# Graph network: masked attention with LayerNorm, gated steps, graph convolution layers

A Trainium2 kernel in raw Bass, and a series of changes to it. Each change is traced through the code, then its result is given.

The kernel runs three layer functions over groups of two batches, with D = 128 and N = 256, so a group is four 128-row tiles, 512 columns in all. Each function supplies one program per engine, and `weave` interleaves the three programs on each engine's queue. In the attention layer slot s starts group s and finishes earlier groups at lags of 1 to 6, in a loop unrolled by `U` = 8. Matmul operands are split into a high F32R part and a low remainder, PSUM banks hold the products, and SBUF halves are chosen by group parity. Counting semaphores, compared with counts taken from the group number, order accesses between engines and dependent steps on one engine.

## The inputs

The reference program's inputs, by name, type and shape:

~~~text
x: float32 [64, 256, 128]
adj: float32 [256, 256]
L0_gnn_q: float32 [128, 128]
L0_gnn_k: float32 [128, 128]
L0_gnn_v: float32 [128, 128]
L1_gnn_w3_w: float32 [128, 256]
L1_gnn_w3_b: float32 [128]
L1_gnn_u3_w: float32 [128, 128]
L1_gnn_u3_b: float32 [128]
L1_gnn_w4_w: float32 [128, 256]
L1_gnn_w4_b: float32 [128]
L1_gnn_w5_w: float32 [128, 256]
L1_gnn_w5_b: float32 [128]
L1_gnn_u5_w: float32 [128, 128]
L1_gnn_u5_b: float32 [128]
L2_gnn_weight_1: float32 [128, 128, 7]
L3_gnn_psi_w: float32 [128, 128]
L3_gnn_psi_b: float32 [128]
L3_gnn_phi1_w: float32 [256, 128]
L3_gnn_phi1_b: float32 [128]
L3_gnn_phi2_w: float32 [128, 128]
L3_gnn_phi2_b: float32 [128]
~~~

## The kernel

This version passes the check below. Parts that the changes do not touch are left out, as marked.

~~~python
from contextlib import ExitStack
import concourse.bass as bass
from concourse import mybir
ALU = mybir.AluOpType
ACT = mybir.ActivationFunctionType
F32 = mybir.dt.float32
F32R = mybir.dt.float32r
EPS = 1e-5
def wait_count(eng, sem, count):
    if not isinstance(count, int) or count > 0:
        eng.wait_ge(sem, count)
def weave(first, second, behind):
    at = None
    for s in first:
        if at is None and s >= behind[0]:
            at = next(second)
        while at is not None and at < len(behind) and behind[at] <= s:
            at = next(second)
        yield s
    yield from second
def adj_resnorm_d4_kernel(nc, t, out):
    BATCHES, N, D = t["x"].shape
    assert D == 128 and N == 256
    KC = N // 128
    GB = 2
    TILES = GB * KC
    COLS = GB * N
    GROUPS = BATCHES // GB
    STEPS = 5
    SCORE = 1.0 / (8.0 * float(D) ** 0.5)
    x_view = t["x"].rearrange("b (c p) d -> p (b c) d", p=128)
    out_view = out.rearrange("b (c p) d -> p (b c) d", p=128)
    with ExitStack() as top:
        def keep(name, shape, dt=F32):
            return top.enter_context(nc.sbuf_tensor(name, shape, dt))
        psum = top.enter_context(nc.psum_tensor("psum", [128, 8, 512], F32))
        x1_dram = nc.dram_tensor("x1_dram", [GROUPS, 128, COLS], F32, kind="Internal").ap()
        h_dram = nc.dram_tensor("h_dram", [GROUPS, 128, COLS], F32, kind="Internal").ap()
# ... lines 39 to 71 left out
                def _(sp):
                    both = weave(attention["sync"](sp), gated["sync"](sp), [31])
                    for _ in weave(both, conv["sync"](sp), [150, 150, 159, 162]):
                        pass
                @block.gpsimd
                def _(pool):
                    both = weave(attention["gpsimd"](pool), gated["gpsimd"](pool), [31, 32, 33, 34])
                    for _ in weave(both, conv["gpsimd"](pool), [155, 159, 162]):
                        pass
                @block.tensor
                def _(pe):
                    both = weave(attention["tensor"](pe), gated["tensor"](pe), [31, 32, 33, 34])
                    for _ in weave(both, conv["tensor"](pe), [154, 158, 162]):
                        pass
                @block.scalar
                def _(act):
                    both = weave(attention["scalar"](act), gated["scalar"](act), [31, 32, 33, 34])
                    for _ in weave(both, conv["scalar"](act), [154, 156, 158, 160, 162]):
                        pass
                @block.vector
                def _(dve):
                    both = weave(attention["vector"](dve), gated["vector"](dve), [31.5, 32.5, 33.5, 34.5])
                    for _ in weave(both, conv["vector"](dve), [154, 158, 162]):
                        pass
def attention_layer(nc, t, psum, env, ctx):
    KC, N, D, GB, TILES, COLS, GROUPS = (env[k] for k in ("KC", "N", "D", "GB", "TILES", "COLS", "GROUPS"))
    x1_dram, ident, adj_t, v, x_view, SCORE = (
        env[k] for k in ("x1_dram", "ident", "adj_t", "v", "x_view", "SCORE"))
    adj_n, adj_t_hi, adj_sq_hi, bias_cols, ones = (
        env[k] for k in ("adj_n", "adj_t_hi", "adj_sq_hi", "bias_cols", "ones"))
    wg_hi, wg_lo, ug_hi, ug_lo, psi_row = (env[k] for k in ("wg_hi", "wg_lo", "ug_hi", "ug_lo", "psi_row"))
    wc_hi, wc_lo, phi1m_hi, phi1m_lo, phi1x_hi, phi1x_lo = (
        env[k] for k in ("wc_hi", "wc_lo", "phi1m_hi", "phi1m_lo", "phi1x_hi", "phi1x_lo"))
    U, R = 8, 4
    LAG_S, LAG_MASK, LAG_OUT, LAG_COMBINE, LAG_NORM, LAG_STORE = 1, 2, 3, 4, 5, 6
    PEELED = 1
    def sb(name, shape, dt=F32):
        return ctx.enter_context(nc.sbuf_tensor(name, shape, dt))
    def sem(name):
        return ctx.enter_context(nc.semaphore(name))
    x_in = sb("x_in", [128, U, TILES, D])
    x_t = sb("x_t", [128, 2, COLS])
    xt_hi = sb("xt_hi", [128, 2, COLS], F32R)
    xt_lo = sb("xt_lo", [128, 2, COLS], F32R)
    p_hi = sb("p_hi", [128, 2, COLS], F32R)
    p_lo = sb("p_lo", [128, 2, COLS], F32R)
    qk_hi = sb("qk_hi", [128, D], F32R)
    qk_lo = sb("qk_lo", [128, D], F32R)
    shift = sb("shift", [128, 2, TILES])
    HALF = TILES // 2
    xv = sb("xv", [128, R, TILES, 132])
    cap = sb("cap", [128, 2 * COLS])
    e = sb("e", [128, R, TILES, N])
    y = sb("y", [128, R, TILES, D])
    x1 = sb("x1", [128, 2, TILES, D])
    den = sb("den", [128, 2, TILES])
    stats = sb("stats", [128, 2, TILES, 6])
    mv = sb("mv", [128, 2, TILES, 2])
    scaled = sb("scaled", [128, 2, TILES])
    zeros, eps = sb("zeros", [128, TILES]), sb("eps", [128, TILES])
    scaled_done = sem("scaled_done")
    rstd = sb("rstd", [128, 2, TILES])
    var_eps = sb("var_eps", [128, 2, TILES])
    minus_half = sb("minus_half", [128, TILES])
    half_set, var_done = sem("half_set"), sem("var_done")
    idle = sb("idle", [128, COLS], mybir.dt.bfloat16)
    idle_set = sem("idle_set")
    q_in, k_in = sb("q_in", [128, D]), sb("k_in", [128, D])
    qk_t = sb("qk_t", [128, 2, D])
    w_in = sb("w_in", [128, 3, 2 * D])
    u_in = sb("u_in", [128, 2, D])
    w_sum = sb("w_sum", [128, 3, D])
    w_dif = sb("w_dif", [128, D])
    conv_in = sb("conv_in", [128, D * 7])
    wcat = sb("wcat", [128, 4, D])
    phi1m = sb("phi1m", [128, D])
    phi1x = sb("phi1x", [128, D])
    row_in = sb("row_in", [128, 1, D])
    row_hi = sb("row_hi", [128, 1, D], F32R)
    B_XT, B_P, B_XV, B_S, B_O = 0, 1, 3, 4, 6
# ... lines 152 to 168 left out
    B_QKT, B_QK, B_ADJ, B_U, B_W = 4, 5, 6, 7, 2
    def run(eng, slot, lags, between=None, second=None):
        for s in range(PEELED * U):
            slot(s // U, s % U)
            if second is not None:
                second(s // U, s % U)
            if between is not None:
                between(s)
        with eng.Fori(PEELED, GROUPS // U - 1) as it:
            for u in range(U):
                slot(it, u)
                if second is not None:
                    second(it, u)
        for s in range(GROUPS - U, GROUPS + lags):
            slot(s // U, s % U)
            if second is not None:
                yield s - 0.5
                second(s // U, s % U)
            yield s
    def live(it, u, lag):
        return not isinstance(it, int) or 0 <= it * U + u - lag < GROUPS
    def sync(sp):
        def slot(it, u):
# ... lines 192 to 195 left out
            if live(it, u, LAG_STORE):
# ... lines 197 to 199 left out
                sp.dma_start(x1_dram[bass.ds(n, 1), :, :].rearrange("o p c -> (o p) c"),
                             x1[:, q, :, :].rearrange("p i d -> p (i d)")).then_inc(x1_out[q], 16)
            if isinstance(it, int) and s == 0:
                sp.dma_start(adj_n[:, :, :], t["adj"].rearrange("(c p) m -> p c m", p=128)).then_inc(adj_loaded, 16)
# ... lines 204 to 216 left out
                sp.dma_start(env["psi"][:, :], t["L3_gnn_psi_w"]).then_inc(rest_loaded, 16)
                sp.dma_start(phi1m[:, :], t["L3_gnn_phi1_w"][0:D, :]).then_inc(phi1m_loaded, 16)
                sp.dma_start(env["phi2_b"][:, :], t["L3_gnn_phi2_b"].rearrange("(o d) -> o d", o=1).broadcast_to([128, D]))\
                  .then_inc(rest_loaded, 16)
                sp.dma_start(phi1x[:, :], t["L3_gnn_phi1_w"][D:2 * D, :]).then_inc(phi1m_loaded, 16)
                sp.dma_start(env["phi2"][:, :], t["L3_gnn_phi2_w"]).then_inc(rest_loaded, 16)
                sp.dma_start(bias_cols[:, 5:6], t["L3_gnn_phi1_b"].rearrange("(p o) -> p o", o=1)).then_inc(rest_loaded, 16)
        yield from run(sp, slot, LAG_STORE)
        sp.wait_ge(rest_loaded, 16 * 4)
        for q in range(2):
            sp.wait_ge(x1_out[q], 16 * GROUPS // 2)
    def gpsimd(pool):
        pool.memset(ident[:, :], 0.0).then_inc(ident_zero, 1)
        pool.wait_ge(ident_zero, 1)
        pool.affine_select(out=ident[:, :], in_=ident[:, :], compare_op=ALU.not_equal, fill=1.0, base=0,
                           pattern=[[-1, 128]], channel_multiplier=1).then_inc(ident_done, 1)
        pool.memset(row_in[:, :, :], 0.0).then_inc(rows_clear, 1)
        pool.memset(xv[:, :, :, D:D + 1], 1.0).then_inc(ones_set, 1)
        pool.memset(zeros[:, :], 0.0)
        pool.memset(eps[:, :], EPS)
        pool.memset(minus_half[:, :], -0.5).then_inc(half_set, 1)
        pool.memset(ones[:, :].bitcast(F32), 1.0)
        pool.wait_ge(half_set, 1)
        def prepare(s):
            if s == 0:
                pool.wait_ge(w_loaded, 16 * 10)
                for i, src in enumerate((1, 2, 0)):
                    op = pool.tensor_tensor(w_sum[:, i, :], w_in[:, src, 0:D], w_in[:, src, D:2 * D], ALU.add)
                op.then_inc(w_summed, 1)
                pool.wait_ge(w_summed, 1)
                pool.tensor_tensor(w_dif[:, :], w_sum[:, 2, :], w_sum[:, 0, :], ALU.subtract).then_inc(w_ready, 1)
                pool.tensor_tensor(bias_cols[:, 6:8], bias_cols[:, 0:2], bias_cols[:, 3:4].broadcast_to([128, 2]), ALU.add)
                pool.tensor_tensor(bias_cols[:, 8:9], bias_cols[:, 2:3], bias_cols[:, 4:5], ALU.add)
            if s == 1:
                pool.wait_ge(adj_loaded, 16)
                pool.tensor_tensor(adj_sq_hi[:, :, :], adj_n[:, :, :], adj_n[:, :, :], ALU.mult)
            if s == 2:
                pool.wait_ge(conv_loaded, 16)
# ... lines 255 to 267 left out
            if s == 4:
                pool.wait_ge(wc_hi_done, 3)
                pool.tensor_tensor(wc_lo[:, :, :], wcat[:, :, :], wc_hi[:, :, :].bitcast(F32), ALU.subtract)
            if s == 5:
                pool.tensor_tensor(phi1m_lo[:, :], phi1m[:, :], phi1m_hi[:, :].bitcast(F32), ALU.subtract)
                pool.tensor_tensor(phi1x_lo[:, :], phi1x[:, :], phi1x_hi[:, :].bitcast(F32), ALU.subtract)
            if s == 6:
                wide = [128, TILES, D]
                pool.wait_ge(row_hi_done, 1)
                pool.tensor_tensor(psi_row[:, :, :], row_in[:, :, :].broadcast_to(wide),
                                   row_hi[:, :, :].bitcast(F32).broadcast_to(wide), ALU.subtract).then_inc(row_lo_done, 1)
                pool.wait_ge(row_lo_done, 1)
                pool.tensor_copy(psi_row[0:1, :, :], row_hi[0:1, :, :].bitcast(F32).broadcast_to([1, TILES, D]))
        def slot(it, u):
            s = it * U + u
            if live(it, u, 0):
                pool.wait_ge(xt_done, s + 1)
                wait_count(pool, s_mm, s - 1)
            if live(it, u, LAG_NORM):
                n, q = s - LAG_NORM, (u - LAG_NORM) % 2
                pool.wait_ge(rstd_done, n + 1)
                wait_count(pool, x1_half_done, n - 1)
                pool.tensor_tensor(scaled[:, q, :], mv[:, q, :, 0], rstd[:, q, :], ALU.mult).then_inc(scaled_done, 1)
                pool.wait_ge(scaled_done, n + 1)
                pool.tensor_tensor(shift[:, q, :], zeros[:, :], scaled[:, q, :], ALU.subtract).then_inc(shift_done, 1)
            if live(it, u, 0):
                pool.tensor_copy(xt_hi[:, u % 2, :], x_t[:, u % 2, :]).then_inc(xt_hi_done, 1)
            if live(it, u, LAG_MASK):
                n, r = s - LAG_MASK, (u - LAG_MASK) % R
                pool.wait_ge(exp_done, n + 1)
                if isinstance(it, int) and n == 0:
                    pool.wait_ge(adj_t_done, 1)
                eb = e[:, r, :, :].rearrange("p (b k) n -> p b (k n)", b=GB)
                mask = adj_t[:, :, :].rearrange("p (o k) n -> p o (k n)", o=1).broadcast_to([128, GB, KC * N])
                pool.tensor_tensor(eb, eb, mask, ALU.mult).then_inc(e_done, 1)
            if live(it, u, LAG_COMBINE):
                n, q = s - LAG_COMBINE, (u - LAG_COMBINE) % 2
                pool.wait_ge(mv_done, n + 1)
                wait_count(pool, x1_done, n - 1)
                wait_count(pool, x1_half_done, n - 1)
                pool.tensor_tensor(var_eps[:, q, :], mv[:, q, :, 1], eps[:, :], ALU.add).then_inc(var_done, 1)
                pool.wait_ge(var_done, n + 1)
                pool.tensor_tensor(rstd[:, q, :], var_eps[:, q, :], minus_half[:, :], ALU.pow).then_inc(rstd_done, 1)
        yield from run(pool, slot, LAG_NORM, prepare)
    def tensor(pe):
        def slot(it, u):
            s = it * U + u
            if live(it, u, 0):
                pe.wait_ge(x_loaded[u], (it + 1) * 16)
                wait_count(pe, xt_lo_done, s)
                for i in range(TILES):
                    mm = pe.transpose(psum[:, B_XT, i * 128:(i + 1) * 128], x_in[:, u, i, :], ident[:, :])
                mm.then_inc(xt_mm, 1)
            if live(it, u, LAG_OUT):
                n, r = s - LAG_OUT, (u - LAG_OUT) % R
                pe.wait_ge(e_done, n + 1)
                pe.wait_ge(xv_done, n + 1)
                if isinstance(it, int) and n == 0:
                    pe.wait_ge(ones_set, 1)
                wait_count(pe, y_done, n)
# ... lines 328 to 334 left out
            if live(it, u, LAG_S):
# ... lines 336 to 338 left out
                for b in range(GB):
                    for k in range(KC):
# ... lines 341 to 345 left out
                        mm = pe.matmul(dst, xt_hi[:, q, tile], p_lo[:, q, cols], start=False, stop=True)
                mm.then_inc(s_mm, 1)
            if live(it, u, 0):
                pe.wait_ge(xt_done, s + 1)
# ... lines 350 to 355 left out
                mm.then_inc(xv_mm, 1)
                pe.wait_ge(xt_lo_done, s + 1)
                if isinstance(it, int) and s == 0:
                    pe.wait_ge(qk_done, 1)
                pe.matmul(psum[:, B_P, :], qk_hi[:, :], xt_hi[:, u % 2, :], start=True, stop=False)
                pe.matmul(psum[:, B_P, :], qk_lo[:, :], xt_hi[:, u % 2, :], start=False, stop=False)
                pe.matmul(psum[:, B_P, :], qk_hi[:, :], xt_lo[:, u % 2, :], start=False, stop=True).then_inc(p_mm, 1)
        def weights(s):
            if s != 1:
                return
            pe.wait_ge(w_ready, 1)
            for i in range(2):
                pe.transpose(psum[:, B_U, i * D:(i + 1) * D], u_in[:, i, :], ident[:, :])
            for i, w in enumerate((w_sum[:, 0, :], w_sum[:, 1, :], w_dif[:, :])):
                mm = pe.transpose(psum[:, B_W, i * D:(i + 1) * D], w, ident[:, :])
            mm.then_inc(w_turned, 1)
# ... lines 372 to 387 left out
    def scalar(act):
        def slot(it, u):
            s = it * U + u
            if live(it, u, LAG_S):
                n, q = s - LAG_S, (u - LAG_S) % 2
                act.wait_ge(p_mm, n + 1)
                wait_count(act, s_mm, n - 1)
                act.copy(p_hi[:, q, :], psum[:, B_P, :]).then_inc(p_hi_done, 1)
            if live(it, u, 0):
                act.wait_ge(xt_mm, s + 1)
                wait_count(act, xv_mm, s - 1)
                act.copy(x_t[:, u % 2, :], psum[:, B_XT, :]).then_inc(xt_done, 1)
            if live(it, u, LAG_MASK):
                n, r = s - LAG_MASK, (u - LAG_MASK) % R
# ... lines 402 to 405 left out
            if live(it, u, LAG_NORM):
                n, q = s - LAG_NORM, (u - LAG_NORM) % 2
                act.wait_ge(shift_done, n + 1)
                if not isinstance(it, int):
                    act.wait_ge(x1_out[q], it * (16 * U // 2) + 16 * ((u - LAG_NORM) // 2))
                elif n >= 2:
                    act.wait_ge(x1_out[q], 16 * (n // 2))
# ... lines 413 to 416 left out
            if live(it, u, LAG_S):
                n = s - LAG_S
                act.wait_ge(s_mm, n + 1)
                wait_count(act, exp_done, n)
                act.activation(cap[:, :], psum[:, B_S:B_S + GB, :].rearrange("p b n -> p (b n)"), ACT.Tanh,
# ... lines 422 to 428 left out
        act.dma_start(v[:, :], t["L0_gnn_v"]).then_inc(v_loaded, 16)
        yield from run(act, slot, LAG_NORM)
    def vector(dve):
        def slot(it, u):
            s = it * U + u
            if live(it, u, LAG_COMBINE):
                dve.wait_ge(stats_done, s - LAG_COMBINE + 1)
                wait_count(dve, shift_done, s - LAG_COMBINE - 1)
                wait_count(dve, x1_done, s - LAG_COMBINE - 1)
            if live(it, u, LAG_S):
                n, q = s - LAG_S, (u - LAG_S) % 2
                dve.wait_ge(p_hi_done, n + 1)
                wait_count(dve, s_mm, n - 1)
                dve.tensor_tensor(p_lo[:, q, :], psum[:, B_P, :], p_hi[:, q, :].bitcast(F32),
                                  ALU.subtract).then_inc(p_lo_done, 1)
            if live(it, u, LAG_COMBINE):
                n, q = s - LAG_COMBINE, (u - LAG_COMBINE) % 2
                for i in range(TILES):
                    op = dve.bn_aggr(mv[:, q, i, 0:2], stats[:, q, i, :])
                op.then_inc(mv_done, 1)
            if live(it, u, 0):
                dve.wait_ge(xt_hi_done, s + 1)
                wait_count(dve, s_mm, s - 1)
                dve.tensor_tensor(xt_lo[:, u % 2, :], psum[:, B_XT, :], xt_hi[:, u % 2, :].bitcast(F32),
                                  ALU.subtract).then_inc(xt_lo_done, 1)
            if live(it, u, LAG_OUT):
                n, r, q = s - LAG_OUT, (u - LAG_OUT) % R, (u - LAG_OUT) % 2
                dve.wait_ge(o_mm, n + 1)
                sums = psum[:, B_O:B_O + GB, :].rearrange("p b (c n) -> p (b c) n", c=KC)
                wait_count(dve, x1_half_done, n - 3)
                dve.reciprocal(den[:, q, :], sums[:, :, D]).then_inc(den_done, 1)
                dve.wait_ge(den_done, n + 1)
                for i in range(TILES):
                    op = dve.scalar_tensor_tensor(out=y[:, r, i, :], in0=sums[:, i, 0:D], scalar=den[:, q, i:i + 1],
                                                  in1=x_in[:, (u - LAG_OUT) % U, i, :], op0=ALU.mult, op1=ALU.add)
                op.then_inc(y_done, 1)
            if live(it, u, LAG_OUT):
                dve.wait_ge(y_done, n + 1)
                for i in range(TILES):
                    op = dve.bn_stats(stats[:, q, i, :], y[:, r, i, :])
                op.then_inc(stats_done, 1)
        def normalise(it, u):
            s = it * U + u
            if live(it, u, LAG_NORM):
                n, q = s - LAG_NORM, (u - LAG_NORM) % 2
                dve.wait_ge(rstd_done, n + 1)
                if not isinstance(it, int):
                    dve.wait_ge(x1_out[q], it * (16 * U // 2) + 16 * ((u - LAG_NORM) // 2))
                elif n >= 2:
                    dve.wait_ge(x1_out[q], 16 * (n // 2))
                for i in range(HALF):
                    op = dve.tensor_scalar(x1[:, q, i, :], y[:, (u - LAG_NORM) % R, i, :], mv[:, q, i, 0:1], rstd[:, q, i:i + 1],
                                           ALU.subtract, ALU.mult)
                op.then_inc(x1_done, 1)
        dve.memset(idle[:, :], 0.0).then_inc(idle_set, 1)
        dve.wait_ge(qk_turned, 1)
        dve.tensor_copy(qk_t[:, :, :], psum[:, B_QKT, 0:2 * D].rearrange("p (k n) -> p k n", k=2)).then_inc(qk_t_done, 1)
        dve.wait_ge(qk_mm, 1)
        dve.tensor_copy(qk_hi[:, :], psum[:, B_QK, 0:D]).then_inc(qk_hi_done, 1)
        dve.wait_ge(qk_hi_done, 1)
        dve.tensor_tensor(qk_lo[:, :], psum[:, B_QK, 0:D], qk_hi[:, :].bitcast(F32), ALU.subtract).then_inc(qk_done, 1)
        dve.wait_ge(adj_turned, 1)
        dve.tensor_copy(adj_t[:, :, :], psum[:, B_ADJ, :].rearrange("p (k n) -> p k n", k=KC)).then_inc(adj_t_done, 1)
        dve.tensor_copy(adj_t_hi[:, :, :], psum[:, B_ADJ, :].rearrange("p (k n) -> p k n", k=KC))
        def weights(s):
            if s != 1:
                return
            dve.wait_ge(w_turned, 1)
            dve.tensor_copy(ug_hi[:, :, :], psum[:, B_U, 0:2 * D].rearrange("p (k n) -> p k n", k=2)).then_inc(w_hi_done, 1)
            dve.tensor_copy(wg_hi[:, :, :], psum[:, B_W, 0:3 * D].rearrange("p (k n) -> p k n", k=3)).then_inc(w_hi_done, 1)
            dve.wait_ge(w_hi_done, 2)
            dve.tensor_tensor(ug_lo[:, :, :], psum[:, B_U, 0:2 * D].rearrange("p (k n) -> p k n", k=2),
                              ug_hi[:, :, :].bitcast(F32), ALU.subtract)
            dve.tensor_tensor(wg_lo[:, :, :], psum[:, B_W, 0:3 * D].rearrange("p (k n) -> p k n", k=3),
                              wg_hi[:, :, :].bitcast(F32), ALU.subtract)
# ... lines 504 to 508 left out
def gated_layer(nc, psum, env, ctx):
    KC, N, D, GB, TILES, COLS, GROUPS, STEPS = (env[k] for k in ("KC", "N", "D", "GB", "TILES", "COLS", "GROUPS", "STEPS"))
# ... lines 511 to 514 left out
    B_R_COL, B_Z, B_C = bias[:, 6:7], bias[:, 7:8], bias[:, 8:9]
    G = 8
    SETS = GROUPS // G
    SET_SLOTS = STEPS * G
    SLOTS = SETS * SET_SLOTS
    def sb(name, shape, dt=F32):
        return ctx.enter_context(nc.sbuf_tensor(name, shape, dt))
    def sem(name):
        return ctx.enter_context(nc.semaphore(name))
# ... lines 524 to 535 left out
    B_HN, B_M, B_R, B_GATE = 0, 1, 2, 4
    B_CAND = (3, 6)
# ... lines 538 to 545 left out
    def run(eng, slot, lags):
        for g in range(G):
            yield g
            slot(0, g, 0)
        with eng.Fori(G, SET_SLOTS, G) as base:
            for g in range(G):
                slot(base, g, None)
        with eng.Fori(1, SETS - 1) as k:
            for g in range(G):
                slot(k * SET_SLOTS, g, k)
            with eng.Fori(G, SET_SLOTS, G) as step:
                for g in range(G):
                    slot(k * SET_SLOTS + step, g, None)
        last = (SETS - 1) * SET_SLOTS
        for g in range(G):
            slot(last, g, SETS - 1)
        with eng.Fori(last + G, SLOTS - G, G) as base:
            for g in range(G):
                slot(base, g, None)
        for s in range(SLOTS - G, SLOTS + lags):
            slot(s // G * G, s % G, None)
            yield s
    def live(base, g, lag):
        return not isinstance(base, int) or 0 <= base + g - lag < SLOTS
    earlier = {}
    def sync(sp):
        def load(g, k):
            sp.dma_start(x1[:, g, :, :].rearrange("p i d -> p (i d)"),
                         x1_dram[bass.ds(k * G + g, 1), :, :].rearrange("o p c -> (o p) c")).then_inc(x1_loaded[g], 16)
        def store(g, k):
            sp.wait_ge(h_done, k * SET_SLOTS + (SET_SLOTS - G + g + 1))
            sp.dma_start(h_dram[bass.ds(k * G + g, 1), :, :].rearrange("o p c -> (o p) c"), h[:, g, :])\
              .then_inc(h_out[g], 16)
# ... lines 579 to 598 left out
    def gpsimd(pool):
        def slot(base, g, k):
# ... lines 601 to 604 left out
            if live(base, g, 3):
# ... lines 606 to 608 left out
                pool.tensor_tensor(rh_lo[:, q, :], rh[:, q, :], rh_hi[:, q, :].bitcast(F32),
                                   ALU.subtract).then_inc(rh_lo_done, 1)
            if live(base, g, 1):
                q = (g - 1) % 2
                pool.tensor_copy(h_hi[:, q, :], h[:, (g - 1) % G, :]).then_inc(h_hi_done, 1)
                pool.wait_ge(h_hi_done, s)
                pool.tensor_tensor(h_lo[:, q, :], h[:, (g - 1) % G, :], h_hi[:, q, :].bitcast(F32),
                                   ALU.subtract).then_inc(h_lo_done, 1)
        yield from run(pool, slot, 3)
    def tensor(pe):
# ... lines 619 to 685 left out
    def scalar(act):
        def slot(base, g, k):
            s = base + g
            if live(base, g, 0):
                act.wait_ge(hn_mm, s + 1)
                wait_count(act, m_mm, s - 1)
                if k is not None:
                    if not (isinstance(k, int) and k == 0):
                        act.wait_ge(h_out[g], k * 16)
                    act.copy(h[:, g, :], psum[:, B_HN, :])
                    act.copy(hn_hi[:, g % 2, :, :], x1[:, g, :, :]).then_inc(hn_hi_done, 1)
                else:
                    act.copy(hn_hi[:, g % 2, :, :].rearrange("p i d -> p (i d)"), psum[:, B_HN, :]).then_inc(hn_hi_done, 1)
# ... lines 699 to 720 left out
    def vector(dve):
        def slot(base, g, k):
            s = base + g
            hg, cb = h[:, (g - 4) % G, :], psum[:, B_CAND[(g - 4) % 2], :]
            if live(base, g, 4):
                dve.wait_ge(c_done, s - 3)
                dve.tensor_tensor(cb, cb, hg, ALU.subtract).then_inc(dif_done, 1)
            if live(base, g, 0):
                dve.wait_ge(hn_hi_done, s + 1)
                src = x1[:, g, :, :].rearrange("p i d -> p (i d)") if k is not None else psum[:, B_HN, :]
                dve.tensor_tensor(hn_lo[:, g % 2, :, :].rearrange("p i d -> p (i d)"), src,
                                  hn_hi[:, g % 2, :, :].rearrange("p i d -> p (i d)").bitcast(F32),
                                  ALU.subtract).then_inc(hn_lo_done, 1)
            if live(base, g, 4):
                dve.wait_ge(dif_done, s - 3)
                dve.wait_ge(z_done, s - 3)
                dve.tensor_tensor(cb, cb, z[:, (g - 4) % 2, :], ALU.mult).then_inc(inc_done, 1)
            if live(base, g, 1):
                dve.wait_ge(m_hi_done, s)
                dve.tensor_tensor(m_lo[:, (g - 1) % 4, :], psum[:, B_M, :], m_hi[:, (g - 1) % 4, :].bitcast(F32),
                                  ALU.subtract).then_inc(m_lo_done, 1)
            if live(base, g, 2):
                q = (g - 2) % 2
                dve.wait_ge(r_done, s - 1)
                wait_count(dve, rh_lo_done, s - 3)
                dve.tensor_tensor(rh[:, q, :], psum[:, B_R, :], h[:, (g - 2) % G, :],
                                  ALU.mult).then_inc(rh_done, 1)
            if live(base, g, 4):
                dve.wait_ge(inc_done, s - 3)
                dve.tensor_tensor(hg, cb, hg, ALU.add).then_inc(h_done, 1)
        yield from run(dve, slot, 4)
    programs = {"sync": sync, "gpsimd": gpsimd, "tensor": tensor, "scalar": scalar, "vector": vector}
# ... lines 753 to 755 left out
def graph_conv_layers(nc, psum, env, ctx, earlier):
    KC, N, D, GB, TILES, COLS, GROUPS = (env[k] for k in ("KC", "N", "D", "GB", "TILES", "COLS", "GROUPS"))
# ... lines 758 to 763 left out
    U = 4
    PEELED = 2
    L_T2, L_W, L_X3, L_F, L_Y3, L_RES = 1, 2, 3, 4, 5, 6
    LN0, LN2, LN1 = 0, 1, 2
    BATCH = 3 * TILES
    def sb(name, shape, dt=F32):
        return ctx.enter_context(nc.sbuf_tensor(name, shape, dt))
    def sem(name):
        return ctx.enter_context(nc.semaphore(name))
# ... lines 773 to 802 left out
    B_C = (0, 4)
    B_T1, B_T23, B_F, B_M = 7, 2, 3, 6
    GATED = earlier["slots"]
# ... lines 806 to 821 left out
    parts_done, terms_done, var_done, rstd_done, rstd_x3_done, shift_done = (
        sem("c_" + n) for n in ("parts_done", "terms_done", "var_done", "rstd_done", "rstd_x3_done", "shift_done"))
    def run(eng, slot, lags, second=None):
        for s in range(PEELED * U):
            yield s if second is None else 2 * s
            slot(s // U, s % U)
            if second is not None:
                yield 2 * s + 1
                second(s // U, s % U)
        with eng.Fori(PEELED, GROUPS // U) as it:
            for u in range(U):
                slot(it, u)
                if second is not None:
                    second(it, u)
        for u in range(lags):
            slot(GROUPS // U + u // U, u % U)
    def live(it, u, lag):
        return not isinstance(it, int) or 0 <= it * U + u - lag < GROUPS
    def upto(count):
        return min(count, GROUPS) if isinstance(count, int) else count
    def flat(ap):
        return ap.rearrange("p i d -> p (i d)")
    def tile(b, c):
        return c * GB + b
    def cols(i):
        return slice(i * 128, (i + 1) * 128)
    def x2t_bank(it, n):
        return B_T1 if isinstance(it, int) and n == 0 else B_T23
    def power(j):
        pair, half = (3 - j) // 2, (3 - j) % 2
        return psum[:, B_C[pair]:B_C[pair] + 2, half * 256:half * 256 + 256]
    def by_block(ap):
        return ap.rearrange("p (c b) d -> p c (b d)", c=KC)
# ... lines 855 to 875 left out
    def gpsimd(pool):
        pool.memset(minus_half[:, :], -0.5).then_inc(half_set, 1)
        pool.wait_ge(half_set, 1)
        def slot(it, u):
            s, p = it * U + u, u % 2
            if live(it, u, L_F):
# ... lines 882 to 886 left out
                pool.tensor_tensor(x3b[:, (u - L_F) % 2, :, :], x3[:, (u - L_F) % 4, :, :],
                                   phi2_b[:, :].rearrange("p (o d) -> p o d", o=1).broadcast_to([128, TILES, D]),
                                   ALU.add).then_inc(x3b_done, 1)
                pool.tensor_copy(x3t_hi[:, :], x3t[:, :]).then_inc(x3t_hi_done, 1)
                pool.wait_ge(x3t_hi_done, n + 1)
                pool.tensor_tensor(x3t_lo[:, :], x3t[:, :], x3t_hi[:, :].bitcast(F32), ALU.subtract).then_inc(x3t_lo_done, 1)
            pool.wait_ge(var_done, s + 1)
            if live(it, u, L_X3):
                early = slice(LN1 * TILES, BATCH)
# ... lines 896 to 898 left out
            if late.start < late.stop:
                pool.tensor_tensor(rstd[:, p, late], var_eps[:, p, late], minus_half[:, late], ALU.pow).then_inc(rstd_done, 1)
                pool.wait_ge(rstd_done, s + 1)
                pool.tensor_tensor(shift[:, p, late], negmean[:, p, late], rstd[:, p, late], ALU.mult).then_inc(shift_done, 1)
        yield from run(pool, slot, L_Y3)
    def tensor(pe):
        def weights(q, pair, c):
            for which, w in ((x2t_hi, wc_hi), (x2t_hi, wc_lo), (x2t_lo, wc_hi)):
                for b in range(GB):
                    dst = psum[:, B_C[pair] + c, :].rearrange("p (j b d) -> p j b d", j=2, b=GB)[:, :, b, :]
                    mm = pe.matmul(dst, which[:, q, cols(tile(b, c))], w[:, 2 * pair:2 * pair + 2, :],
                                   start=(b == 0 and which is x2t_hi and w is wc_hi), stop=(which is x2t_lo),
                                   skip_group_check=True)
            return mm
        def spread(n, level):
            pe.wait_ge(c_lo_done[level], n + 1)
            for c in range(KC):
                dst = power(2 - level)[:, c, :]
                for k in range(KC):
                    lhs = adj_hi[:, k, c * 128:(c + 1) * 128]
                    pe.matmul(dst, lhs, flat(c_hi[:, level, k * GB:(k + 1) * GB, :]), start=False, stop=False,
                              skip_group_check=True)
                    mm = pe.matmul(dst, lhs, flat(c_lo[:, level, k * GB:(k + 1) * GB, :]), start=False,
                                   stop=(k == KC - 1), skip_group_check=True)
            mm.then_inc(a_mm[level], 1)
# ... lines 924 to 1013 left out
    def scalar(act):
        def inner_hi(n, level, ready):
            act.wait_ge(ready, n + 1)
            wait_count(act, a_mm[level], n)
            act.copy(by_block(c_hi[:, level, :, :]), power(3 - level)).then_inc(c_hi_done[level], 1)
        def slot(it, u):
# ... lines 1020 to 1031 left out
            if live(it, u, L_RES):
                n, p, q = s - L_RES, (u - 1) % 2, u % 2
                act.wait_ge(shift_done, n + L_Y3 + 1)
                if not isinstance(it, int) or n >= 2:
                    act.wait_ge(res_out[q], it * (16 * U // 2) + 16 * ((u - L_RES) // 2))
# ... lines 1037 to 1060 left out
        def normalise_x2(it, u):
            s = it * U + u
            if live(it, u, 0):
                p = u % 2
                act.wait_ge(shift_done, s + 1)
                wait_count(act, y2_done, s - 3)
                for i in range(TILES):
                    j = LN0 * TILES + i
                    op = act.activation(x2[:, u % 4, i, :], y1[:, u % 2, i, :], ACT.Identity,
                                        bias=shift[:, p, j:j + 1], scale=rstd[:, p, j:j + 1])
                op.then_inc(x2_done, 1)
        yield from run(act, slot, L_RES, normalise_x2)
    def vector(dve):
        dve.memset(stats[:, :, :], 0.0).then_inc(stats_clear, 1)
        dve.wait_ge(stats_clear, 1)
        def inner_lo(n, level):
            dve.wait_ge(c_hi_done[level], n + 1)
            dve.tensor_tensor(by_block(c_lo[:, level, :, :]), power(3 - level),
                              by_block(c_hi[:, level, :, :]).bitcast(F32), ALU.subtract).then_inc(c_lo_done[level], 1)
        def moments_of(which, src):
            for i in range(TILES):
                op = dve.bn_stats(stats[:, which * TILES + i, :], src(i))
            op.then_inc(bn_done[which], 1)
        def slot(it, u):
            s, p = it * U + u, u % 2
            w, m = s - L_W, s - L_F
            if live(it, u, L_Y3):
# ... lines 1088 to 1091 left out
                dve.tensor_tensor(flat(y3[:, q, :, :]), psum[:, B_M, :], flat(x3b[:, q, :, :]),
                                  ALU.add).then_inc(y3_done, 1)
                dve.wait_ge(y3_done, n + 1)
                moments_of(LN2, lambda i: y3[:, q, i, :])
            if live(it, u, L_W):
                inner_lo(w, 0)
            if live(it, u, L_F):
                dve.wait_ge(f_hi_done, m + 1)
                dve.scalar_tensor_tensor(out=flat(f_lo[:, :, :]), in0=psum[:, B_F, :], scalar=0.0,
                                         in1=flat(f_hi[:, :, :]).bitcast(F32), op0=ALU.max,
                                         op1=ALU.subtract).then_inc(f_lo_done, 1)
            if live(it, u, 0):
                dve.wait_ge(y1_mm, s + 1)
                wait_count(dve, x2_done, s - 1)
                dve.tensor_tensor(y1[:, u % 2, :, :].rearrange("p (c b) d -> p c b d", c=KC),
                                  psum[:, B_T1, :].rearrange("p (c b d) -> p c b d", c=KC, b=GB),
                                  x1[:, u % 2, :, :].rearrange("p (b c) d -> p c b d", b=GB),
                                  ALU.add).then_inc(y1_done, 1)
                dve.wait_ge(y1_done, s + 1)
                moments_of(LN0, lambda i: y1[:, u % 2, i, :])
# ... lines 1112 to 1117 left out
            dve.tensor_tensor(moments[:, p, :, :], stats[:, :, 0:3], stats[:, :, 3:6], ALU.add)
            dve.tensor_tensor(parts[:, 0, :], stats[:, :, 1], stats[:, :, 4], ALU.subtract).then_inc(parts_done, 1)
            dve.wait_ge(parts_done, s + 1)
            dve.tensor_scalar(parts[:, 1, :], moments[:, p, :, 2], 1.0 / D, EPS, ALU.mult, ALU.add)
            dve.scalar_tensor_tensor(out=parts[:, 2, :], in0=parts[:, 0, :], scalar=0.25, in1=parts[:, 0, :],
                                     op0=ALU.mult, op1=ALU.mult)
            dve.tensor_scalar(negmean[:, p, :], moments[:, p, :, 1], -0.5, None, ALU.mult).then_inc(terms_done, 1)
            dve.wait_ge(terms_done, s + 1)
            dve.tensor_tensor(var_eps[:, p, :], parts[:, 1, :], parts[:, 2, :], ALU.add).then_inc(var_done, 1)
            if live(it, u, L_F):
                dve.wait_ge(msg_hi_done, m + 1)
                dve.tensor_tensor(msg_lo[:, :], psum[:, B_M, :], msg_hi[:, :].bitcast(F32),
                                  ALU.subtract).then_inc(msg_lo_done, 1)
            if live(it, u, L_W):
                inner_lo(w, 2)
# ... lines 1133 to 1140 left out
            if live(it, u, L_T2):
# ... lines 1142 to 1144 left out
                dve.tensor_tensor(x2t_lo[:, q, :], psum[:, x2t_bank(it, n), :], x2t_hi[:, q, :].bitcast(F32),
                                  ALU.subtract).then_inc(x2t_lo_done, 1)
            if live(it, u, L_W):
                dve.wait_ge(a_mm[2], w + 1)
                wait_count(dve, x3_done, w)
                dve.tensor_tensor(by_block(y2[:, :, :]), power(0), by_block(x2[:, (u - L_W) % 4, :, :]),
                                  ALU.add).then_inc(y2_done, 1)
                dve.wait_ge(y2_done, w + 1)
                moments_of(LN1, lambda i: y2[:, i, :])
        yield from run(dve, slot, L_Y3)
    return {"sync": sync, "gpsimd": gpsimd, "tensor": tensor, "scalar": scalar, "vector": vector}
_INS = ["x", "adj", "L0_gnn_q", "L0_gnn_k", "L0_gnn_v", "L1_gnn_w3_w", "L1_gnn_w3_b", "L1_gnn_u3_w", "L1_gnn_u3_b",
        "L1_gnn_w4_w", "L1_gnn_w4_b", "L1_gnn_w5_w", "L1_gnn_w5_b", "L1_gnn_u5_w", "L1_gnn_u5_b", "L2_gnn_weight_1",
        "L3_gnn_psi_w", "L3_gnn_psi_b", "L3_gnn_phi1_w", "L3_gnn_phi1_b", "L3_gnn_phi2_w", "L3_gnn_phi2_b"]
def kernel(**inputs):
# ... lines 1160 to 1165 left out
    for name in _INS:
        a = _np.ascontiguousarray(inputs[name])
        arrays[f"in_{name}_dram"] = a
        args[name] = nc.dram_tensor(f"in_{name}_dram", a.shape, _mybir.dt.from_np(a.dtype), kind="ExternalInput").ap()
    shape = inputs["x"].shape
    out = nc.dram_tensor("out_dram", shape, _mybir.dt.float32, kind="ExternalOutput").ap()
# ... lines 1172 to 1175 left out
~~~

## The check

Each version is built for the chip and then run in the instruction-level simulator with its race detector on. The run must end, and the outputs must be finite and agree with the reference within bounds. A version can fail by a data race (a PSUM bank conflict among them), a semaphore race, a deadlock, NaN or inf, wrong values, a read of memory that it has not written, or a refusal by the build. The simulator fills memory that was never written with NaN and refuses most reads of bytes that still belong to an earlier tile.

## Change 1, to the kernel above

~~~diff
--- before.py
+++ after.py
@@ -93,6 +93,17 @@
                     both = weave(attention["vector"](dve), gated["vector"](dve), [31.5, 32.5, 33.5, 34.5])
                     for _ in weave(both, conv["vector"](dve), [154, 158, 162]):
                         pass
+def combine_stats(dve, stats, moments, parts, var_eps, parts_done, terms_done, var_done, n):
+    D = 128
+    dve.tensor_tensor(moments[:, :, :], stats[:, :, 0:3], stats[:, :, 3:6], ALU.add)
+    dve.tensor_tensor(parts[:, 0, :], stats[:, :, 1], stats[:, :, 4], ALU.subtract).then_inc(parts_done, 1)
+    dve.wait_ge(parts_done, n + 1)
+    dve.tensor_scalar(parts[:, 1, :], moments[:, :, 2], 1.0 / D, EPS, ALU.mult, ALU.add)
+    dve.scalar_tensor_tensor(out=parts[:, 2, :], in0=parts[:, 0, :], scalar=0.25, in1=parts[:, 0, :],
+                             op0=ALU.mult, op1=ALU.mult)
+    dve.tensor_scalar(moments[:, :, 1], moments[:, :, 1], -0.5, None, ALU.mult).then_inc(terms_done, 1)
+    dve.wait_ge(terms_done, n + 1)
+    dve.tensor_tensor(var_eps, parts[:, 1, :], parts[:, 2, :], ALU.add).then_inc(var_done, 1)
 def attention_layer(nc, t, psum, env, ctx):
     KC, N, D, GB, TILES, COLS, GROUPS = (env[k] for k in ("KC", "N", "D", "GB", "TILES", "COLS", "GROUPS"))
     x1_dram, ident, adj_t, v, x_view, SCORE = (
@@ -446,11 +457,6 @@
                 for i in range(TILES):
                     op = dve.bn_aggr(mv[:, q, i, 0:2], stats[:, q, i, :])
                 op.then_inc(mv_done, 1)
-            if live(it, u, 0):
-                dve.wait_ge(xt_hi_done, s + 1)
-                wait_count(dve, s_mm, s - 1)
-                dve.tensor_tensor(xt_lo[:, u % 2, :], psum[:, B_XT, :], xt_hi[:, u % 2, :].bitcast(F32),
-                                  ALU.subtract).then_inc(xt_lo_done, 1)
             if live(it, u, LAG_OUT):
                 n, r, q = s - LAG_OUT, (u - LAG_OUT) % R, (u - LAG_OUT) % 2
                 dve.wait_ge(o_mm, n + 1)
~~~

The change adds a module-level function `combine_stats` and deletes from the vector program's `slot` the subtraction that writes `xt_lo` and increments `xt_lo_done`. Two things are to be checked: whether every wait on `xt_lo_done` in the tensor program has an increment that satisfies it, and whether `xt_lo` is written before the `B_P` matmul that takes it as an operand.

In the tensor program's slot 0 the transposes into `B_XT` pass `wait_count(pe, xt_lo_done, s)`, because a count of 0 issues no wait. Later in that slot stands `pe.wait_ge(xt_lo_done, s + 1)`, which asks for 1. The deleted subtraction ended in `.then_inc(xt_lo_done, 1)`, one increment per live slot against PE's `s + 1`. The diff puts no increment in its place, since defining `combine_stats` issues no instruction. The count stays 0 and PE stops.

The `B_P` matmuls stand behind that wait, so `p_mm` stays 0. ACT's slot 1 begins with `act.wait_ge(p_mm, n + 1)` for n = 0, so `p_hi_done` stays 0 and `xt_done` stays 1. Pool's slot 1 stops at `pool.wait_ge(xt_done, s + 1)`, asking for 2, and DVE's at `dve.wait_ge(p_hi_done, n + 1)`, asking for 1.

The third `B_P` matmul reads `xt_lo[:, u % 2, :]`, whose write went with the increment. That second fault is never met, because PE halts in front of the matmul. PE waits on an increment that no instruction makes, ACT, Pool and DVE wait on work behind PE's wait, and the kernel deadlocks.

Verdict: it deadlocks.

Result: the version deadlocked.

~~~text
DeadlockException: Deadlock detected!
simulate(): machine quiescent with 18 timeline(s) still parked — deadlock:
  core 0 I-1912: parked on SemWait { wait: SyncWait { sync_type: semaphore, id: 158, ant_name: Some("xt_lo_done"), wait_mode: sem_ge_imm, wait_value: Some(1), wait_reg: None }, receive_overhead_ns: 12 }
  core 0 I-6411: parked on SemWait { wait: SyncWait { sync_type: semaphore, id: 152, ant_name: Some("p_mm"), wait_mode: sem_ge_imm, wait_value: Some(1), wait_reg: None }, receive_overhead_ns: 8 }
  core 0 I-6413: parked on DeviceAcquire { device: Engine { engine: Activation, component: WAIT_STAGE }, role: OTHER, parts: DeviceParts { mask: 65535, mode: 0 } }
  core 0 I-6415: parked on DeviceAcquire { device: Engine { engine: Activation, component: WAIT_STAGE }, role: OTHER, parts: DeviceParts { mask: 65535, mode: 0 } }
[cut]
~~~

## Change 2, to the kernel above

This one passes the check and is taken as given; a later change starts from it.

~~~diff
--- before.py
+++ after.py
@@ -93,6 +93,17 @@
                     both = weave(attention["vector"](dve), gated["vector"](dve), [31.5, 32.5, 33.5, 34.5])
                     for _ in weave(both, conv["vector"](dve), [154, 158, 162]):
                         pass
+def combine_stats(dve, stats, moments, parts, var_eps, parts_done, terms_done, var_done, n):
+    D = 128
+    dve.tensor_tensor(moments[:, :, :], stats[:, :, 0:3], stats[:, :, 3:6], ALU.add)
+    dve.tensor_tensor(parts[:, 0, :], stats[:, :, 1], stats[:, :, 4], ALU.subtract).then_inc(parts_done, 1)
+    dve.wait_ge(parts_done, n + 1)
+    dve.tensor_scalar(parts[:, 1, :], moments[:, :, 2], 1.0 / D, EPS, ALU.mult, ALU.add)
+    dve.scalar_tensor_tensor(out=parts[:, 2, :], in0=parts[:, 0, :], scalar=0.25, in1=parts[:, 0, :],
+                             op0=ALU.mult, op1=ALU.mult)
+    dve.tensor_scalar(moments[:, :, 1], moments[:, :, 1], -0.5, None, ALU.mult).then_inc(terms_done, 1)
+    dve.wait_ge(terms_done, n + 1)
+    dve.tensor_tensor(var_eps, parts[:, 1, :], parts[:, 2, :], ALU.add).then_inc(var_done, 1)
 def attention_layer(nc, t, psum, env, ctx):
     KC, N, D, GB, TILES, COLS, GROUPS = (env[k] for k in ("KC", "N", "D", "GB", "TILES", "COLS", "GROUPS"))
     x1_dram, ident, adj_t, v, x_view, SCORE = (
~~~

## Change 3, on top of change 2

~~~diff
--- before.py
+++ after.py
@@ -138,9 +138,7 @@
     den = sb("den", [128, 2, TILES])
     stats = sb("stats", [128, 2, TILES, 6])
     mv = sb("mv", [128, 2, TILES, 2])
-    scaled = sb("scaled", [128, 2, TILES])
-    zeros, eps = sb("zeros", [128, TILES]), sb("eps", [128, TILES])
-    scaled_done = sem("scaled_done")
+    negmean = sb("negmean", [128, 2, TILES])
     rstd = sb("rstd", [128, 2, TILES])
     var_eps = sb("var_eps", [128, 2, TILES])
     minus_half = sb("minus_half", [128, TILES])
@@ -243,8 +241,6 @@
                            pattern=[[-1, 128]], channel_multiplier=1).then_inc(ident_done, 1)
         pool.memset(row_in[:, :, :], 0.0).then_inc(rows_clear, 1)
         pool.memset(xv[:, :, :, D:D + 1], 1.0).then_inc(ones_set, 1)
-        pool.memset(zeros[:, :], 0.0)
-        pool.memset(eps[:, :], EPS)
         pool.memset(minus_half[:, :], -0.5).then_inc(half_set, 1)
         pool.memset(ones[:, :].bitcast(F32), 1.0)
         pool.wait_ge(half_set, 1)
@@ -298,9 +294,7 @@
                 n, q = s - LAG_NORM, (u - LAG_NORM) % 2
                 pool.wait_ge(rstd_done, n + 1)
                 wait_count(pool, x1_half_done, n - 1)
-                pool.tensor_tensor(scaled[:, q, :], mv[:, q, :, 0], rstd[:, q, :], ALU.mult).then_inc(scaled_done, 1)
-                pool.wait_ge(scaled_done, n + 1)
-                pool.tensor_tensor(shift[:, q, :], zeros[:, :], scaled[:, q, :], ALU.subtract).then_inc(shift_done, 1)
+                pool.tensor_tensor(shift[:, q, :], negmean[:, q, :], rstd[:, q, :], ALU.mult).then_inc(shift_done, 1)
             if live(it, u, 0):
                 pool.tensor_copy(xt_hi[:, u % 2, :], x_t[:, u % 2, :]).then_inc(xt_hi_done, 1)
             if live(it, u, LAG_MASK):
@@ -313,11 +307,9 @@
                 pool.tensor_tensor(eb, eb, mask, ALU.mult).then_inc(e_done, 1)
             if live(it, u, LAG_COMBINE):
                 n, q = s - LAG_COMBINE, (u - LAG_COMBINE) % 2
-                pool.wait_ge(mv_done, n + 1)
+                pool.wait_ge(var_done, n + 1)
                 wait_count(pool, x1_done, n - 1)
                 wait_count(pool, x1_half_done, n - 1)
-                pool.tensor_tensor(var_eps[:, q, :], mv[:, q, :, 1], eps[:, :], ALU.add).then_inc(var_done, 1)
-                pool.wait_ge(var_done, n + 1)
                 pool.tensor_tensor(rstd[:, q, :], var_eps[:, q, :], minus_half[:, :], ALU.pow).then_inc(rstd_done, 1)
         yield from run(pool, slot, LAG_NORM, prepare)
     def tensor(pe):
@@ -457,11 +449,9 @@
                 for i in range(TILES):
                     op = dve.bn_aggr(mv[:, q, i, 0:2], stats[:, q, i, :])
                 op.then_inc(mv_done, 1)
-            if live(it, u, 0):
-                dve.wait_ge(xt_hi_done, s + 1)
-                wait_count(dve, s_mm, s - 1)
-                dve.tensor_tensor(xt_lo[:, u % 2, :], psum[:, B_XT, :], xt_hi[:, u % 2, :].bitcast(F32),
-                                  ALU.subtract).then_inc(xt_lo_done, 1)
+                dve.wait_ge(mv_done, n + 1)
+                dve.tensor_scalar(var_eps[:, q, :], mv[:, q, :, 1], EPS, None, ALU.add)
+                dve.tensor_scalar(negmean[:, q, :], mv[:, q, :, 0], -1.0, None, ALU.mult).then_inc(var_done, 1)
             if live(it, u, LAG_OUT):
                 n, r, q = s - LAG_OUT, (u - LAG_OUT) % R, (u - LAG_OUT) % 2
                 dve.wait_ge(o_mm, n + 1)
@@ -473,6 +463,11 @@
                     op = dve.scalar_tensor_tensor(out=y[:, r, i, :], in0=sums[:, i, 0:D], scalar=den[:, q, i:i + 1],
                                                   in1=x_in[:, (u - LAG_OUT) % U, i, :], op0=ALU.mult, op1=ALU.add)
                 op.then_inc(y_done, 1)
+            if live(it, u, 0):
+                dve.wait_ge(xt_hi_done, s + 1)
+                wait_count(dve, s_mm, s - 1)
+                dve.tensor_tensor(xt_lo[:, u % 2, :], psum[:, B_XT, :], xt_hi[:, u % 2, :].bitcast(F32),
+                                  ALU.subtract).then_inc(xt_lo_done, 1)
             if live(it, u, LAG_OUT):
                 dve.wait_ge(y_done, n + 1)
                 for i in range(TILES):
~~~

The change computes `var_eps` and a new `negmean` on the vector engine, drops `scaled`, `zeros` and `eps`, and issues the `xt_lo` subtraction after the `y` instructions. Two things are to be checked: whether the tensor program can reach each `o_mm` increment without the `xt_lo_done` count queued behind it, and whether `var_done` and `shift_done` order all accesses to `var_eps` and `negmean`.

In slot s DVE's `y` block waits `dve.wait_ge(o_mm, n + 1)` for group s - 3, and the subtraction raising `xt_lo_done` to s + 1 is queued behind it. PE's slot s runs its `LAG_OUT` block before `pe.wait_ge(xt_lo_done, s + 1)`. Ahead of that block stand the wait on `x_loaded[u]`, which counts loads, and `wait_count(pe, xt_lo_done, s)`, met by DVE's slot s - 1. Inside it, `wait_count(pe, y_done, n)` asks for s - 3, also met there. Its waits on `e_done` and `xv_done` are for group s - 3, which got its scores in PE's slot s - 2, raised `xv_mm` in slot s - 3 and is masked in Pool's slot s - 1. No circle forms.

For group n DVE waits `mv_done`, writes `var_eps[:, q, :]`, then `negmean[:, q, :]`; the second carries `var_done`. The Trainium skill's PSUM page calls VectorE's queue strict FIFO. Pool's `pow` waits for `var_done` n + 1, and the product with `negmean` waits for `rstd_done` n + 1, raised by that `pow`. Group n + 2 reuses half q, and `wait_count(dve, shift_done, s - LAG_COMBINE - 1)` then asks for n + 1. Both of group n's reads have finished before either tensor is overwritten.

Verdict: it passes the check.

Result: the version passed the check.

## Change 4, on top of change 3

~~~diff
--- before.py
+++ after.py
@@ -93,17 +93,6 @@
                     both = weave(attention["vector"](dve), gated["vector"](dve), [31.5, 32.5, 33.5, 34.5])
                     for _ in weave(both, conv["vector"](dve), [154, 158, 162]):
                         pass
-def combine_stats(dve, stats, moments, parts, var_eps, parts_done, terms_done, var_done, n):
-    D = 128
-    dve.tensor_tensor(moments[:, :, :], stats[:, :, 0:3], stats[:, :, 3:6], ALU.add)
-    dve.tensor_tensor(parts[:, 0, :], stats[:, :, 1], stats[:, :, 4], ALU.subtract).then_inc(parts_done, 1)
-    dve.wait_ge(parts_done, n + 1)
-    dve.tensor_scalar(parts[:, 1, :], moments[:, :, 2], 1.0 / D, EPS, ALU.mult, ALU.add)
-    dve.scalar_tensor_tensor(out=parts[:, 2, :], in0=parts[:, 0, :], scalar=0.25, in1=parts[:, 0, :],
-                             op0=ALU.mult, op1=ALU.mult)
-    dve.tensor_scalar(moments[:, :, 1], moments[:, :, 1], -0.5, None, ALU.mult).then_inc(terms_done, 1)
-    dve.wait_ge(terms_done, n + 1)
-    dve.tensor_tensor(var_eps, parts[:, 1, :], parts[:, 2, :], ALU.add).then_inc(var_done, 1)
 def attention_layer(nc, t, psum, env, ctx):
     KC, N, D, GB, TILES, COLS, GROUPS = (env[k] for k in ("KC", "N", "D", "GB", "TILES", "COLS", "GROUPS"))
     x1_dram, ident, adj_t, v, x_view, SCORE = (
@@ -483,8 +472,8 @@
                 elif n >= 2:
                     dve.wait_ge(x1_out[q], 16 * (n // 2))
                 for i in range(HALF):
-                    op = dve.tensor_scalar(x1[:, q, i, :], y[:, (u - LAG_NORM) % R, i, :], mv[:, q, i, 0:1], rstd[:, q, i:i + 1],
-                                           ALU.subtract, ALU.mult)
+                    op = dve.tensor_scalar(x1[:, q, i, :], y[:, (u - LAG_NORM) % R, i, :], negmean[:, q, i:i + 1], rstd[:, q, i:i + 1],
+                                           ALU.add, ALU.mult)
                 op.then_inc(x1_done, 1)
         dve.memset(idle[:, :], 0.0).then_inc(idle_set, 1)
         dve.wait_ge(qk_turned, 1)
~~~

The change removes the function `combine_stats` and makes `normalise` add `negmean` where it subtracted the mean held in `mv`. Two things are to be checked: whether `negmean[:, q, :]` holds group `n`'s negated mean from the wait on `rstd_done` until `x1` is written, and whether no remaining code refers to `combine_stats`.

DVE writes `negmean[:, q, :]` for group n in slot n + 4, and that instruction raises `var_done` to n + 1. Pool's `pow` waits for that count and raises `rstd_done`, so `dve.wait_ge(rstd_done, n + 1)` in `normalise` proves the write complete. The Trainium skill's VectorE page says that the pipeline drain does not make a same-engine read after write safe, and that a semaphore does. The half is next written for group n + 2 in slot n + 6, whose first waits include `wait_count(dve, x1_done, s - LAG_COMBINE - 1)`, asking for n + 1. Group n's last `normalise` instruction raises that count. Group n + 1 uses the other half. Adding -mean and multiplying by `rstd` equals the former subtract and multiply, and both [128, 1] scalars are F32.

The removed `combine_stats` was a module-level definition, and the diffs leading here add no call to it. The kernel printed at the top has no function of that name, so its left-out lines cannot depend on one. The convolution layer's `slot` writes its own `moments` and `parts` steps inline. No name is left unresolved, and `x1` keeps its value.

Verdict: it passes the check.

Result: the version passed the check.

## Change 5, on top of change 3

~~~diff
--- before.py
+++ after.py
@@ -483,8 +483,8 @@
                 elif n >= 2:
                     dve.wait_ge(x1_out[q], 16 * (n // 2))
                 for i in range(HALF):
-                    op = dve.tensor_scalar(x1[:, q, i, :], y[:, (u - LAG_NORM) % R, i, :], mv[:, q, i, 0:1], rstd[:, q, i:i + 1],
-                                           ALU.subtract, ALU.mult)
+                    op = dve.tensor_scalar(x1[:, q, i, :], y[:, (u - LAG_NORM) % R, i, :], negmean[:, q, i:i + 1], rstd[:, q, i:i + 1],
+                                           ALU.add, ALU.mult)
                 op.then_inc(x1_done, 1)
         dve.memset(idle[:, :], 0.0).then_inc(idle_set, 1)
         dve.wait_ge(qk_turned, 1)
~~~

The change makes `normalise` form `x1` by adding `negmean` and multiplying by `rstd`, where it subtracted the mean held in `mv` before the same multiply. Two things are to be checked: whether the wait on `rstd_done` guarantees that group `n`'s write of `negmean` has landed, and whether `negmean[:, q, :]` is not rewritten for a later group before `normalise` has read it.

For group n the `negmean` instruction follows `dve.wait_ge(mv_done, n + 1)` and ends in `.then_inc(var_done, 1)`, so a count of n + 1 means group n's negated mean is in SBUF. Pool reads `var_eps` only after `pool.wait_ge(var_done, n + 1)`, and that `pow` raises `rstd_done`. When `dve.wait_ge(rstd_done, n + 1)` in `normalise` passes, both scalar operands have landed. This wait matters although one engine writes and reads `negmean`: the Trainium skill's VectorE page measures a [P, 1] scalar read stale when no semaphore separates two consecutive instructions.

`U` = 8 is even, so half q belongs to groups of one parity, and the next writer of the half is group n + 2 in slot n + 6. That slot opens with `wait_count(dve, x1_done, s - LAG_COMBINE - 1)`, which asks for n + 1. The count is raised once per group, on the last of the `HALF` = 2 instructions of `normalise`. Group n's reads therefore end before the rewrite. The `ALU.add` of -mean gives the difference that the subtract gave, and `ALU.mult` by `rstd` is unchanged.

Verdict: it passes the check.

Result: the version passed the check.
